# A change to a kernel

A Trainium2 kernel in Tile for eight cores. Each change is traced through the code before it is run; then its result is given, and at the end why.

## The inputs

From the reference program:

~~~python
kernel_name = 'mk_seq_postln_d1_jaxref_r8_03d467'
~~~

The reference program's inputs, by name, type and shape, before any split over the cores:

~~~text
L0_attn_x: bfloat16 [1, 2048, 128]
L0_attn_W_in: bfloat16 [784, 128]
L0_attn_dt_W: bfloat16 [16, 16]
L0_attn_dt_b: bfloat16 [16]
L0_attn_A_log: bfloat16 [16]
L0_attn_D_param: bfloat16 [16]
L0_attn_W_out: bfloat16 [128, 128]
L0_attn_norm_w: bfloat16 [128]
L0_ffn_keys: bfloat16 [16, 128]
L0_ffn_w1: bfloat16 [16, 512, 128]
L0_ffn_b1: bfloat16 [16, 512]
L0_ffn_w2: bfloat16 [16, 128, 512]
L0_ffn_b2: bfloat16 [16, 128]
L0_ffn_rw: bfloat16 [16, 128]
L0_ffn_rb: bfloat16 [16]
~~~

## The kernel

This version passes the check below.

~~~python
import math
import numpy as np
import ml_dtypes
from concourse import mybir
import concourse.bass as bass
BF = mybir.dt.bfloat16
F32 = mybir.dt.float32
ACTF = mybir.ActivationFunctionType
ALU = mybir.AluOpType
AX = mybir.AxisListType
SH = ("core_a", "core_b", "hbm")
def input_shard_spec():
    return {
        "L0_attn_x": (None, SH, None),
        "L0_ffn_w1": (SH, None, None),
        "L0_ffn_w2": (SH, None, None),
        "L0_ffn_b1": (SH, None),
    }
def _consts():
    k = np.arange(128)[:, None]
    t = np.arange(128)[None, :]
    same = (k // 64) == (t // 64)
    i64 = np.arange(64)[None, :]
    ident = (k == t).astype(np.float32)
    tst = (same & (k > t)).astype(np.float32)
    tst128 = (k > t).astype(np.float32)
    ublk = (same & (k <= t)).astype(np.float32)
    cent = ident - 1.0 / 128
    mneg = np.where(i64 < (k % 64), -30000.0, 0.0).astype(np.float32)
    tri = ((k % 64) <= i64).astype(np.float32)
    bd = ((k // 16) == (i64 // 8)).astype(np.float32)
    lo = (k[:, 0] < 64).astype(np.float32)
    on, ze = np.ones(128, np.float32), np.zeros(128, np.float32)
    ind = np.stack([lo, on, on, on, ze, ze, ze, lo, on, lo], 1)
    cb = np.concatenate([tst, tst128, ublk, cent, mneg, tri, bd, ind], 1).astype(ml_dtypes.bfloat16)
    pres = ident.copy()
    pres[:, 127] = -1.0
    pres[127, :] = 0.0
    nh = np.full((128, 2), -0.5, np.float32)
    cf = np.concatenate([ident, pres, nh], 1).astype(np.float32)
    return cb, cf
def kernel(tc, ins, outs):
    nc = tc.nc
    V, S, P, T = nc.vector, nc.scalar, nc.gpsimd, nc.tensor
    x_d, win_d, dtw_d = ins["L0_attn_x"], ins["L0_attn_W_in"], ins["L0_attn_dt_W"]
    cb_np, cf_np = _consts()
    cb_d = nc.inline_tensor(cb_np, name="cbk")
    cf_d = nc.inline_tensor(cf_np, name="cfk")
    G = [list(range(8))]
    pid = V.partition_id()
    C128 = 1.0 / math.sqrt(128.0)
    with tc.sbuf_pool(name="sb", bufs=1) as sb, tc.psum_pool(name="ps", bufs=1) as ps, \
            tc.sbuf_pool(name="sh", bufs=12) as shp, tc.manual_schedule():
        def st(shape, dt, name):
            return sb.tile(shape, dt, name=name)
        def bk(k, dt=F32):
            return ps.tile([128, 512 if dt == F32 else 1024], dt, name="b%d" % k, tag="b%d" % k)
        xb = st([128, 2, 128], BF, "xb")
        wn = st([128, 6, 128], BF, "wn")
        wl = st([16, 128], BF, "wl")
        dtw = st([16, 16], BF, "dtw")
        cb = st([128, 714], BF, "cb")
        cf = st([128, 258], F32, "cf")
        wo = st([128, 128], BF, "wo")
        dtb = st([1, 16], BF, "dtb")
        ad = st([1, 32], BF, "ad")
        nw = st([128, 1], BF, "nw")
        keys = st([16, 128], BF, "keys")
        rw = st([16, 128], BF, "rw")
        rb = st([16, 1], BF, "rb")
        b2 = st([16, 128], BF, "b2")
        w1n = st([128, 2, 512], BF, "w1n")
        w2n = st([128, 2, 512], BF, "w2n")
        b1 = st([128, 2, 4], BF, "b1")
        ident = st([128, 128], BF, "ident")
        ones = st([128, 512], BF, "ones")
        wall = st([128, 2, 8, 1024], BF, "wall")
        wmine = st([128, 2, 1024], BF, "wmine")
        rx = st([128, 9, 18], F32, "rx")
        tx = st([128, 18], F32, "tx")
        gout = st([128, 2, 8, 128], BF, "gout")
        fin = st([128, 256], BF, "fin")
        u1 = st([128, 2, 132], F32, "u1")
        acc = st([128, 2, 132], F32, "acc")
        xpf = st([128, 2, 128], F32, "xpf")
        wTe = st([128, 256], BF, "wTe")
        wTo = st([128, 256], BF, "wTo")
        nc.sync.dma_start(out=xb[:], in_=x_d[0].rearrange("(t p) d -> p t d", p=128))
        nc.sync.dma_start(out=dtw[:], in_=dtw_d[:, :])
        nc.sync.dma_start(out=wl[:], in_=win_d[768:784])
        nc.sync.dma_start(out=wn[:, 0:4], in_=win_d[0:512].rearrange("(t p) d -> p t d", p=128))
        V.memset(ones[:], 1.0)
        P.dma_start(out=dtb[:], in_=ins["L0_attn_dt_b"][:].unsqueeze(0))
        P.dma_start(out=ad[:, 0:16], in_=ins["L0_attn_A_log"][:].unsqueeze(0))
        P.memset(ident[:], 0.0)
        P.affine_select(out=ident[:], in_=ident[:], compare_op=ALU.not_equal, fill=1.0, base=0, pattern=[[-1, 128]], channel_multiplier=1)
        P.dma_start(out=ad[:, 16:32], in_=ins["L0_attn_D_param"][:].unsqueeze(0))
        nc.sync.dma_start(out=keys[:], in_=ins["L0_ffn_keys"][:, :])
        nc.sync.dma_start(out=rw[:], in_=ins["L0_ffn_rw"][:, :])
        nc.sync.dma_start(out=wn[:, 4:6], in_=win_d[512:768].rearrange("(t p) d -> p t d", p=128))
        nc.sync.dma_start(out=cb[:], in_=cb_d[:, :])
        nc.sync.dma_start(out=w1n[:], in_=ins["L0_ffn_w1"].rearrange("e (p t) d -> p e (t d)", p=128))
        nc.sync.dma_start(out=b1[:], in_=ins["L0_ffn_b1"].rearrange("e (p t) -> p e t", p=128))
        nc.sync.dma_start(out=w2n[:], in_=ins["L0_ffn_w2"].rearrange("e d f -> d e f"))
        nc.sync.dma_start(out=nw[:], in_=ins["L0_attn_norm_w"][:].unsqueeze(1))
        nc.sync.dma_start(out=wo[:], in_=ins["L0_attn_W_out"][:, :])
        nc.sync.dma_start(out=rb[:], in_=ins["L0_ffn_rb"][:].unsqueeze(1))
        nc.sync.dma_start(out=cf[:], in_=cf_d[:, :])
        nc.sync.dma_start(out=b2[:], in_=ins["L0_ffn_b2"][:, :])
        S.preload_act_table_set("natural_log_exp_and_others")
        tst, tst128, ublk, cent = (cb[:, 128 * j:128 * (j + 1)] for j in range(4))
        mneg, tri, bdm = (cb[:, 512 + 64 * j:512 + 64 * (j + 1)] for j in range(3))
        ind = [cb[:, 704 + 5 * t:709 + 5 * t] for t in range(2)]
        identf, pres = cf[:, 0:128], cf[:, 128:256]
        nhalf = cf[:, 256:258]
        V.memset(wTe[:], 0.0)
        V.memset(wTo[:], 0.0)
        V.memset(rx[:, 0, :], 0.0)
        step = st([128, 17], F32, "step")
        V.memset(step[:, 0:9], 1.0)
        V.memset(step[:, 9:17], 0.0)
        before = st([128, 9], F32, "before")
        after = st([128, 9], F32, "after")
        V.tensor_copy(before[:], step[:, bass.ds(8 - pid, 9)])
        V.tensor_scalar(after[:], before[:], -1.0, 1.0, ALU.mult, ALU.add)
        V.memset(u1[:, :, 128:129], math.sqrt(128e-5))
        epsr = st([1, 2], BF, "epsr")
        e_hi = float(ml_dtypes.bfloat16(math.sqrt(128e-6) * (1 - 2.0 ** -8)))
        V.memset(epsr[:, 0:1], e_hi)
        V.memset(epsr[:, 1:2], math.sqrt(128e-6 - e_hi * e_hi))
        V.memset(xpf[:, :, 127:128], 1.0)
        def busy(t_, n, w=128):
            for _ in range(n):
                T.matmul(t_[:, 0:w], ones[:, 0:128], ones[:, 0:w], start=True, stop=True)
        scr = bk(6)
        busy(scr, 4, 512)
        xt2 = bk(2, BF)
        T.transpose(xt2[:16, 0:16], dtw[:], ident[:16, :16])
        dtwT = st([16, 16], BF, "dtwT")
        V.tensor_copy(dtwT[:], xt2[:16, 0:16])
        xt = bk(0, BF)
        for t in range(2):
            T.transpose(xt[:, 128 * t:128 * (t + 1)], xb[:, t, :], ident[:])
        xT = st([128, 256], BF, "xT")
        V.tensor_copy(xT[:], xt[:, 0:256])
        dp = bk(3)
        T.matmul(dp[:, 0:16], wl[:], dtwT[:], start=True, stop=True)
        wdt = st([128, 16], BF, "wdt")
        V.tensor_copy(wdt[:], dp[:, 0:16])
        cctx = tc.collective(replica_groups=G, shared_outs=[wall[:], rx[:], gout[:]], sems=8)
        cc = cctx.__enter__()
        dp = bk(7)
        dtp = dp[:, 0:32]
        bc = bk(4)
        sk = dict(skip_group_check=True)
        busy(scr, 1)
        T.matmul(dtp, ones[0:1, 0:128], dtb[:].unsqueeze(1).to_broadcast([1, 2, 16]), start=True, stop=False, **sk)
        busy(scr, 1)
        for t in range(2):
            T.matmul(dtp[:, 16 * t:16 * t + 16], xT[:, 128 * t:128 * t + 128], wdt[:], start=False, stop=(t == 1), **sk)
        na = st([128, 32], F32, "na")
        S.activation(na[:], dtp, ACTF.Abs)
        ee = st([128, 32], F32, "ee")
        S.activation(ee[:], na[:], ACTF.Exp, scale=-1.0)
        ll = st([128, 32], F32, "ll")
        S.activation(ll[:], ee[:], ACTF.Ln, bias=1.0)
        w0p = bk(5, BF)
        for j in range(4):
            T.transpose(w0p[:, 128 * j:128 * (j + 1)], wn[:, j, :], ident[:])
        busy(scr, 4)
        T.matmul(bc[:, 0:32], ones[0:1, 0:128], ad[:], start=True, stop=True)
        wT = st([128, 512], BF, "wT")
        posA = st([128, 16], F32, "posA")
        S.activation(posA[:], bc[:, 0:16], ACTF.Exp)
        dt = st([128, 32], F32, "dt")
        V.scalar_tensor_tensor(dt[:], dtp, 0.0, ll[:], ALU.max, ALU.add)
        V.tensor_copy(wT[:], w0p[:, 0:512])
        dA = st([128, 2, 16], BF, "dA")
        V.scalar_tensor_tensor(dA[:], dt[:].rearrange("p (t h) -> p t h", t=2), -1.0,
                               posA[:].unsqueeze(1).to_broadcast([128, 2, 16]), ALU.mult, ALU.mult)
        dAf = dA[:].rearrange("p t h -> p (t h)")
        Db = st([128, 16], F32, "Db")
        S.copy(Db[:], bc[:, 16:32])
        ksq = st([16, 128], F32, "ksq")
        nk = st([16, 1], F32, "nk")
        S.activation(ksq[:], keys[:], ACTF.Square, accum_out=nk[:])
        busy(scr, 3)
        nat = [bk(1), bk(2)]
        bnat = st([128, 2, 256], BF, "bnat")
        o1 = bk(4)
        T.matmul(nat[0][:], xT[:, 0:128], wT[:], start=True, stop=True)
        T.matmul(o1[:, 0:16], tst128, dA[:, 0], start=True, stop=False)
        T.matmul(o1[:, 0:16], ones[:, 0:128], dA[:, 1], start=False, stop=True)
        T.matmul(o1[:, 16:48], tst128, dAf, start=True, stop=True)
        T.matmul(o1[:, 48:80], tst, dAf, start=True, stop=True)
        T.matmul(nat[1][:], xT[:, 128:256], wT[:], start=True, stop=True)
        k2 = st([16, 128], F32, "k2")
        k3 = st([16, 128], F32, "k3")
        P.tensor_tensor(k2[:], keys[:], keys[:], ALU.add)
        P.tensor_tensor(k2[:], k2[:], rw[:], ALU.add)
        P.tensor_scalar(k3[:], k2[:], k2[:, 127:128], None, ALU.subtract)
        dAr = st([128, 2, 16, 16], BF, "dAr")
        for t in range(2):
            P.tensor_copy(dAr[:, t], dA[:, t, :].unsqueeze(2).to_broadcast([128, 16, 16]))
        def rep(t, g):
            return dAr[:, t, 8 * g:8 * g + 8, :].rearrange("p h n -> p (h n)")
        w1p = bk(6, BF)
        for j in range(2):
            T.transpose(w1p[:, 128 * j:128 * (j + 1)], wn[:, 4 + j, :], ident[:])
        cwv = w1p[:, 0:256].rearrange("p (h n) -> p h n", n=16)
        wev = wTe[:].rearrange("p (h n) -> p h n", n=16)
        wov = wTo[:].rearrange("p (h n) -> p h n", n=16)
        dp2 = bk(7)
        for g in range(2):
            for t in range(2):
                T.matmul(dp2[:, 5 * g:5 * g + 5], rep(t, g), ind[t], start=(t == 0), stop=(t == 1))
        clp = bk(3)
        for g in range(2):
            for t in range(2):
                T.matmul(clp[:, 256 * g + 128 * t:256 * g + 128 * t + 128], rep(t, g), ublk, start=True, stop=True)
        de = st([128, 5, 16], F32, "de")
        S.activation(de[:].rearrange("p v h -> p (v h)"), o1[:, 0:80], ACTF.Exp)
        S.copy(bnat[:, 1], nat[1][:, 256:512])
        dec = st([128, 2, 5], F32, "dec")
        dpv = dp2[:, 0:10].rearrange("p (g c) -> p g c", g=2)
        S.activation(tx[:, 0:2], dpv[:, :, 3], ACTF.Exp)
        S.activation(dec[:], dpv, ACTF.Exp)
        R = st([128, 2, 4, 4, 64], BF, "R")
        def mkR(eng, t, a):
            hd = dA[:, t, :].rearrange("p (g a r) -> p a g r", g=2, a=4)[:, a]
            eng.tensor_tensor(R[:, t, a].rearrange("p (g r) i -> p g r i", g=2), tri.unsqueeze(1).unsqueeze(1).to_broadcast([128, 2, 2, 64]),
                              hd.unsqueeze(3).to_broadcast([128, 2, 2, 64]), ALU.mult)
        mkR(V, 0, 0)
        V.tensor_copy(bnat[:, 0], nat[0][:, 256:512])
        for a in range(3):
            mkR(P, 1, a)
        w127 = [st([128, 4], BF, f"w127{e}") for e in range(2)]
        w1v = [w1n[:, e].rearrange("p (t d) -> p t d", t=4) for e in range(2)]
        for e in range(2):
            P.tensor_scalar(w127[e][:], w1v[e][:, :, 127], -1.0, None, ALU.mult)
            P.tensor_copy(w1v[e][:, :, 127], b1[:, e])
        sc = st([128, 5, 16], F32, "sc")
        dtv = dt[:].rearrange("p (t h) -> p t h", t=2)
        V.tensor_tensor(sc[:, 0:1], de[:, 0:1], dtv[:, 0:1], ALU.mult)
        V.tensor_tensor(sc[:, 1:5].rearrange("p (s t) h -> p s t h", s=2), de[:, 1:5].rearrange("p (s t) h -> p s t h", s=2),
                        dtv.unsqueeze(1).to_broadcast([128, 2, 2, 16]), ALU.mult)
        wx = [st([128, 128], BF, f"wx{j}") for j in range(5)]
        def mkwx(eng, out, src, scal):
            eng.tensor_tensor(out.rearrange("p (h q) -> p h q", h=16), src.rearrange("p (h q) -> p h q", h=16),
                              scal.unsqueeze(2).to_broadcast([128, 16, 8]), ALU.mult)
        mkwx(V, wx[0][:], nat[0][:, 0:128], sc[:, 0])
        mkwx(V, wx[2][:], nat[1][:, 0:128], sc[:, 2])
        el = st([128, 2, 256], BF, "el")
        S.activation(el[:].rearrange("p g t -> p (g t)"), clp[:], ACTF.Exp)
        scr = bk(5)
        busy(scr, 4)
        sp = bk(0)
        for g in range(2):
            for i, (t, v) in enumerate([(0, 0), (1, 2)]):
                T.matmul(sp[:, 64 * g:64 * g + 64], bnat[:, t, 128 * g:128 * g + 128], wx[v][:, 64 * g:64 * g + 64], start=(i == 0), stop=(i == 1))
        V.tensor_copy(wev[:, 0::2], cwv[:, 0::2])
        V.tensor_copy(wov[:, 1::2], cwv[:, 1::2])
        wTc = st([128, 256], BF, "wTc")
        tm = st([128, 2, 64], F32, "tm")
        V.tensor_tensor(tm[:], sp[:, 0:128].rearrange("p (g c) -> p g c", g=2), bdm.unsqueeze(1).to_broadcast([128, 2, 64]), ALU.mult)
        V.tensor_reduce(tx[:, 2:18].rearrange("p (g q) -> p g q", g=2), tm[:].rearrange("p g (h q) -> p g q h", h=8), axis=AX.X, op=ALU.add)
        n1 = cc.remote_dma_broadcast_einops(rx[:, 1:9, :], tx[:], remote_sem=cc.sems[1], repeat="R p f -> S p R f")
        cc.wait_inc(cc.sems[1], n1, acquire=[rx[:]])
        sk = dict(skip_group_check=True)
        bt = st([128, 2, 256], BF, "bt")
        cm = st([128, 2, 2, 256], BF, "cm")
        xz = st([128, 2, 256], BF, "xz")
        wx0 = st([128, 2, 128], BF, "wx0")
        wTD = st([128, 128], BF, "wTD")
        clo = st([128, 2, 256], BF, "clo")
        cco = st([128, 2, 256], BF, "cco")
        hb = st([128, 4, 2, 64], BF, "hb")
        Sx, Ls, cbs = [], [], {}
        def decay(a, k):
            d = bk(k)
            T.matmul(d[:], ident[:], mneg.unsqueeze(1).to_broadcast([128, 8, 64]), start=True, stop=False)
            for t in range(2):
                T.matmul(d[:, 256 * t:256 * t + 256], tst, R[:, t, a].rearrange("p h i -> p (h i)"), start=False, stop=(t == 1))
            return d
        def decay_exp(a, d):
            L = st([128, 512], BF, f"L{a}")
            S.activation(L[:], d[:], ACTF.Exp)
            Ls.append(L)
        def scores(a, k):
            d = bk(k)
            for t in range(2):
                for c in range(2):
                    for g in range(2):
                        tok = 128 * t + 64 * c
                        T.matmul(d[64 * c:64 * c + 64, 256 * t + 128 * g:256 * t + 128 * g + 128],
                                 bt[32 * a:32 * a + 32, g, tok:tok + 64], cm[32 * a:32 * a + 32, :, g, tok:tok + 64],
                                 start=True, stop=True)
            cbs[a] = d
        def smul(a):
            s_ = st([128, 512], BF, f"S{a}")
            V.tensor_tensor(s_[:], cbs[a][:], Ls[a][:], ALU.mult)
            Sx.append(s_)
        def prep_w1(e, k):
            hw = bk(k)
            for t in range(4):
                T.matmul(hw[:, 128 * t:128 * t + 128], w1v[e][:, t], ident[:], start=True, stop=False, **sk)
                T.matmul(hw[0:127, 128 * t:128 * t + 128], w127[e][:, t:t + 1].to_broadcast([128, 127]), ident[:], start=False, stop=True, **sk)
            return hw
        def prep_w2(e, k):
            hw = bk(k)
            for t in range(4):
                T.matmul(hw[:, 128 * t:128 * t + 128], w2n[:, e, t:512:4], cent, start=True, stop=True)
            return hw
        def prep_out(e, u, hw):
            S.copy(wmine[:, e, 512 * u:512 * u + 512], hw[:])
        def send(e, u):
            f = slice(512 * u, 512 * u + 512)
            sem = cc.sems[2 + 2 * e + u]
            n = cc.remote_dma_broadcast_einops(wall[:, e, :, f], wmine[:, e, f], remote_sem=sem, repeat="R p f -> S p R f")
            cc.wait_inc(sem, n, acquire=[wall[:, e, :, f]])
        bp = bk(4)
        for g in range(2):
            T.matmul(bp[:, 256 * g:256 * g + 256], wT[:, 256 + 128 * g:256 + 128 * g + 128], xT[:], start=True, stop=True)
        S.copy(bt[:].rearrange("p g t -> p (g t)"), bp[:])
        d0 = decay(0, 3)
        cq = [bk(6), bk(7)]
        for q, w_ in enumerate([wTe, wTo]):
            for g in range(2):
                T.matmul(cq[q][:, 256 * g:256 * g + 256], w_[:, 128 * g:128 * g + 128], xT[:], start=True, stop=True)
            S.copy(cm[:, q].rearrange("p g t -> p (g t)"), cq[q][:])
        V.tensor_copy(wTc[:], w1p[:, 0:256])
        mkR(V, 0, 1)
        mkwx(V, wx[1][:], nat[0][:, 0:128], sc[:, 1])
        mkwx(V, wx[3][:], nat[0][:, 0:128], sc[:, 3])
        mkwx(V, wx[4][:], nat[1][:, 0:128], sc[:, 4])
        for t in range(2):
            S.copy(xz[:, t], nat[t][:, 0:256])
        mkR(V, 0, 2)
        mkR(P, 1, 3)
        mkR(P, 0, 3)
        sa = st([128, 2, 8, 9], F32, "sa")
        sT = st([128, 16, 9], F32, "sT")
        sH = st([128, 16, 9], F32, "sH")
        am = st([128, 2, 9], F32, "am")
        P.tensor_tensor(am[:], rx[:, :, 0:2].rearrange("p r g -> p g r"), before[:].unsqueeze(1).to_broadcast([128, 2, 9]), ALU.mult)
        P.tensor_tensor(am[:], am[:], after[:].unsqueeze(1).to_broadcast([128, 2, 9]), ALU.add)
        P.tensor_copy(sa[:], am[:].unsqueeze(2).to_broadcast([128, 2, 8, 9]))
        P.tensor_tensor(sT[:], rx[:, :, 2:18].rearrange("p q c -> p c q"), before[:].unsqueeze(1).to_broadcast([128, 16, 9]), ALU.mult)
        zc = st([128, 2, 128], BF, "zc")
        wp = prep_w1(0, 4)
        lp = bk(5)
        for g in range(2):
            gs = slice(64 * g, 64 * g + 64)
            T.matmul(lp[:, 128 + 64 * g:192 + 64 * g], bnat[:, 0, 128 * g:128 * g + 128], wx[1][:, gs], start=True, stop=True)
        for g in range(2):
            gs = slice(64 * g, 64 * g + 64)
            T.matmul(lp[:, 64 * g:64 + 64 * g], bnat[0:64, 0, 128 * g:128 * g + 128], wx[3][0:64, gs], start=True, stop=True)
            T.matmul(lp[:, 256 + 64 * g:320 + 64 * g], bnat[0:64, 1, 128 * g:128 * g + 128], wx[4][0:64, gs], start=True, stop=True)
        cfull = bk(0)
        for g in range(2):
            T.matmul(cfull[:, 256 * g:256 * g + 256], wTc[:, 128 * g:128 * g + 128], xT[:], start=True, stop=True)
        V.tensor_tensor(hb[:, 0:3].rearrange("p c g q -> p (c g) q"), lp[:, 0:384].rearrange("p (k q) -> p k q", q=64),
                        bdm.unsqueeze(1).to_broadcast([128, 6, 64]), ALU.mult)
        prep_out(0, 0, wp)
        send(0, 0)
        mkwx(P, wTD[:], wT[:, 0:128], Db[:])
        for t in range(2):
            mkwx(P, wx0[:, t], xz[:, t, 0:128], dtv[:, t])
        decay_exp(0, d0)
        d1 = decay(1, 6)
        decay_exp(1, d1)
        scores(1, 7)
        scores(0, 4)
        V.tensor_tensor(clo[:].rearrange("p g t -> p (g t)"), cfull[:], el[:].rearrange("p g t -> p (g t)"), ALU.mult)
        V.tensor_scalar(zc[:], xz[:, :, 128:256], -80.0, None, ALU.max)
        d2 = decay(2, 1)
        decay_exp(2, d2)
        scores(2, 2)
        d3 = decay(3, 3)
        V.tensor_tensor_scan(sH[:].rearrange("p c q -> p (c q)"), sa[:].rearrange("p g c q -> p (g c q)"), sT[:].rearrange("p c q -> p (c q)"), 0.0, ALU.mult, ALU.add)
        smul(0)
        scores(3, 4)
        th = st([128, 2, 128], F32, "th")
        S.activation(th[:], zc[:], ACTF.Exp, scale=-1.0)
        decay_exp(3, d3)
        S.activation(th[:], th[:], ACTF.Ln, bias=1.0)
        S.activation(th[:], th[:], ACTF.Exp, scale=-1.0)
        P.tensor_copy(cco[:, :, 0:64], clo[:, :, 0:64])
        for g in range(2):
            P.tensor_tensor(cco[:, g, 64:256].rearrange("p (c i) -> p c i", c=3), clo[:, g, 64:256].rearrange("p (c i) -> p c i", c=3),
                            dec[:, g, 0:3].unsqueeze(2).to_broadcast([128, 3, 64]), ALU.mult)
        nwf = st([128, 1], F32, "nwf")
        P.tensor_copy(nwf[:], nw[:])
        P.tensor_tensor(k3[:, 127:128], rb[:], nk[:], ALU.subtract)
        for g in range(2):
            V.scalar_tensor_tensor(hb[:, 3, g], hb[:, 1, g], dec[:, g, 4:5], hb[:, 2, g], ALU.mult, ALU.add)
        hin = st([128, 2, 64], BF, "hin")
        V.tensor_tensor(hin[:].rearrange("p g (h q) -> p g h q", h=8), bdm.rearrange("p (h q) -> p h q", h=8).unsqueeze(1).to_broadcast([128, 2, 8, 8]),
                        sH[:, :, 8].rearrange("p (g q) -> p g q", g=2).unsqueeze(2).to_broadcast([128, 2, 8, 8]), ALU.mult)
        smul(1)
        smul(2)
        smul(3)
        sz = st([128, 2, 128], F32, "sz")
        for t in range(2):
            P.tensor_tensor(sz[:, t], th[:, t], xz[:, t, 128:256], ALU.mult)
        yp = [bk(5), bk(0)]
        def skip(t):
            T.matmul(yp[t][:, 128:130], ones[0:1, 0:128], epsr[:], start=True, stop=True, **sk)
            T.matmul(yp[t][:, 0:128], xT[:, 128 * t:128 * t + 128], wTD[:], start=True, stop=False, **sk)
            for c in range(max(1, 2 * t), 2 * t + 2):
                q = c % 2
                for g in range(2):
                    T.matmul(yp[t][64 * q:64 * q + 64, 64 * g:64 * g + 64], clo[:, g, 64 * c:64 * c + 64], hb[:, [0, 1, 3][c - 1], g, :],
                             start=False, stop=False, **sk)
        def carry(t):
            for g in range(2):
                T.matmul(yp[t][:, 64 * g:64 * g + 64], cco[:, g, 128 * t:128 * t + 128], hin[:, g, :], start=False, stop=False, **sk)
        def intra(t, a):
            for q in range(2):
                for g in range(2):
                    for r in range(2):
                        h = 8 * g + 2 * a + r
                        off = 256 * t + 128 * g + 64 * r
                        T.matmul(yp[t][64 * q:64 * q + 64, 8 * h:8 * h + 8],
                                 Sx[a][64 * q:64 * q + 64, off:off + 64], wx0[64 * q:64 * q + 64, t, 8 * h:8 * h + 8],
                                 start=False, stop=(a == 3 and q == 1 and g == 1 and r == 1), **sk)
        y2 = st([128, 2, 128], BF, "y2")
        yT = st([128, 2, 128], BF, "yT")
        sq = st([128, 2, 132], F32, "sq")
        ms = st([128, 2], F32, "ms")
        rr = st([128, 2], F32, "rr")
        ss = st([128, 2], F32, "ss")
        rs = st([128, 2], F32, "rs")
        xfb = st([128, 256], BF, "xfb")
        xff = st([128, 256], F32, "xff")
        kT = st([128, 16], F32, "kT")
        def ysq(t):
            S.activation(sq[:, t, 0:130], yp[t][:, 0:130], ACTF.Square, scale=C128, accum_out=ms[:, t:t + 1])
            P.tensor_tensor(rr[:, t:t + 1], ms[:, t:t + 1], nhalf[:, 0:1], ALU.pow)
        def ygate(t):
            V.tensor_tensor(y2[:, t], yp[t][:, 0:128], sz[:, t], ALU.mult)
        ao = {}
        xfp = {}
        def ytr(t):
            yt = bk(3 + t, BF)
            T.transpose(yt[:, 0:128], y2[:, t], ident[:])
            V.tensor_copy(yT[:, t], yt[:, 0:128])
        def proj(t):
            ao[t] = bk(2 - t)
            T.matmul(ao[t][:, 0:128], yT[:, t], woT[:], start=True, stop=True)
        def ln1(t):
            V.scalar_tensor_tensor(u1[:, t, 0:128], ao[t][:, 0:128], rr[:, t:t + 1], xc[:, t], ALU.mult, ALU.add)
            V.scalar_tensor_tensor(sq[:, t, 0:129], u1[:, t, 0:129], 1.0 / 128, u1[:, t, 0:129], ALU.mult, ALU.mult, accum_out=ss[:, t:t + 1])
            P.tensor_tensor(rs[:, t:t + 1], ss[:, t:t + 1], nhalf[:, 0:1], ALU.pow)
        def ln1x(t):
            V.tensor_scalar(xpf[:, t, 0:127], u1[:, t, 0:127], rs[:, t:t + 1], None, ALU.mult)
            xfp[t] = bk(3 + t)
            T.transpose(xfp[t][:, 0:128], xpf[:, t], identf)
        wp = prep_w2(0, 1)
        prep_out(0, 1, wp)
        send(0, 1)
        skip(0)
        intra(0, 0)
        intra(0, 1)
        carry(0)
        intra(0, 2)
        intra(0, 3)
        wxp = bk(6)
        T.matmul(wxp[:, 0:128], wo[:], cent, start=True, stop=True)
        for t in range(2):
            T.matmul(wxp[:, 128 + 128 * t:256 + 128 * t], xT[:, 128 * t:128 * t + 128], cent, start=True, stop=True)
        T.transpose(wxp[:, 384:400], k3[:], identf[:16, :16])
        ysq(0)
        ygate(0)
        woT = st([128, 128], BF, "woT")
        V.tensor_scalar(woT[:], wxp[:, 0:128], nwf[:], None, ALU.mult)
        xc = st([128, 2, 128], F32, "xc")
        S.copy(xc[:].rearrange("p t d -> p (t d)"), wxp[:, 128:384])
        S.copy(kT[:], wxp[:, 384:400])
        S.preload_act_table_set("gelu_and_others")
        ytr(0)
        skip(1)
        proj(0)
        for a in range(4):
            intra(1, a)
            if a == 1:
                carry(1)
        wp = prep_w1(1, 6)
        ln1(0)
        ygate(1)
        ysq(1)
        prep_out(1, 0, wp)
        ln1x(0)
        ytr(1)
        V.tensor_copy(xfb[:, 0:128], xfp[0][:, 0:128])
        S.copy(xff[:, 0:128], xfp[0][:, 0:128])
        wp = prep_w2(1, 5)
        proj(1)
        prep_out(1, 1, wp)
        ln1(1)
        send(1, 0)
        send(1, 1)
        units = [(h, r, j) for h in range(2) for j in range(2) for r in range(8)]
        NU = len(units)
        AHEAD = 9
        DONE0 = 23
        hid = {}
        def mm1p(i):
            s, r, j = units[i]
            hp = bk([1, 2, 6, 3, 4][i % 5])
            for t in range(4):
                T.matmul(hp[:, 128 * t:128 * t + 128], wall[:, s, r, 128 * t:128 * t + 128], xfb[:, 128 * j:128 * j + 128], start=True, stop=True)
            hid[i] = (shp.tile([128, 512], BF, name="hs"), hp)
        def mm1a(i):
            S.activation(hid[i][0][:], hid[i][1][:], ACTF.Gelu)
        def mm1(i):
            mm1p(i)
            mm1a(i)
        gate = st([128, 2, 16], F32, "gate")
        ops = {}
        def mm2p(i):
            s, r, j = units[i]
            if i < 4:
                op = ops[0][0] if i else bk(0)
                f = 128 * i
            else:
                op, f = bk([5, 0][i % 2]), 0
            for t in range(4):
                T.matmul(op[:, f:f + 128], hid[i][0][:, 128 * t:128 * t + 128], wall[:, s, r, 512 + 128 * t:512 + 128 * t + 128], start=(t == 0), stop=(t == 3))
            ops[i] = (op, f)
        def mm2v(i):
            s, r, j = units[i]
            e = 2 * r + s
            op, f = ops[i]
            if i in (0, 8):
                V.tensor_scalar(acc[:, j, 0:128], op[:, f:f + 128], gate[:, j, e:e + 1], None, ALU.mult)
            else:
                V.scalar_tensor_tensor(acc[:, j, 0:128], op[:, f:f + 128], gate[:, j, e:e + 1], acc[:, j, 0:128], ALU.mult, ALU.add)
        def mm2(i):
            mm2p(i)
            mm2v(i)
        lg_ps = bk(7)
        m8 = st([128, 2, 8], F32, "m8")
        lz = st([128, 2, 16], F32, "lz")
        tg = st([128, 2, 16], F32, "tg")
        mk = st([128, 2, 16], F32, "mk")
        den = st([128, 2, 16], F32, "den")
        num = st([128, 2, 16], F32, "num")
        rec = st([128, 2, 16], F32, "rec")
        gb = st([128, 2, 16], BF, "gb")
        gsum = st([128, 2], F32, "gsum")
        def logits(j):
            T.matmul(lg_ps[:, 16 * j:16 * j + 16], xff[:, 128 * j:128 * j + 128], kT[:], start=True, stop=True)
        def route_a(j):
            lg = lg_ps[:, 16 * j:16 * j + 16]
            V.max(m8[:, j], lg)
            V.tensor_tensor(lz[:, j], lg, m8[:, j, 0:1].to_broadcast([128, 16]), ALU.subtract)
            V.tensor_tensor(mk[:, j], lg, m8[:, j, 3:4].to_broadcast([128, 16]), ALU.is_ge)
            S.activation(tg[:, j], lz[:, j], ACTF.Tanh, scale=0.5)
        def route_b(j):
            V.tensor_scalar(den[:, j], tg[:, j], -1.0, 1.0, ALU.mult, ALU.add)
            V.reciprocal(rec[:, j], den[:, j])
            V.scalar_tensor_tensor(num[:, j], tg[:, j], 1.0, mk[:, j], ALU.add, ALU.mult)
            V.tensor_tensor(gate[:, j], num[:, j], rec[:, j], ALU.mult)
        def route_c(j):
            V.tensor_copy(gb[:, j], gate[:, j])
            V.tensor_reduce(gsum[:, j:j + 1], gate[:, j], axis=AX.X, op=ALU.add)
            V.tensor_scalar(acc[:, j, 128:129], gsum[:, j:j + 1], math.sqrt(128e-5), None, ALU.mult)
        b2m = st([16, 1], F32, "b2m")
        b2c = st([16, 128], BF, "b2c")
        V.tensor_reduce(b2m[:], b2[:], axis=AX.X, op=ALU.add)
        V.tensor_scalar(b2m[:], b2m[:], 1.0 / 128, None, ALU.mult)
        V.tensor_scalar(b2c[:], b2[:], b2m[:], None, ALU.subtract)
        gT = st([16, 256], BF, "gT")
        mm1p(0)
        logits(0)
        mm1p(1)
        mm1a(0)
        route_a(0)
        mm1a(1)
        ln1x(1)
        V.tensor_copy(xfb[:, 128:256], xfp[1][:, 0:128])
        S.copy(xff[:, 128:256], xfp[1][:, 0:128])
        mm1(2)
        route_b(0)
        mm1(3)
        logits(1)
        mm1(4)
        route_a(1)
        mm1(5)
        route_b(1)
        for i in range(6, AHEAD):
            mm1(i)
        for j in range(2):
            route_c(j)
        s2 = st([128, 2], F32, "s2")
        rs2 = st([128, 2], F32, "rs2")
        def ln_square(j):
            V.scalar_tensor_tensor(sq[:, j, 0:129], acc[:, j, 0:129], 1.0 / 128, acc[:, j, 0:129], ALU.mult, ALU.mult, accum_out=s2[:, j:j + 1])
            P.tensor_tensor(rs2[:, j:j + 1], s2[:, j:j + 1], nhalf[:, 0:1], ALU.pow)
        def ln_out(j):
            V.tensor_scalar(fin[:, 128 * j:128 * j + 128], acc[:, j, 0:128], rs2[:, j:j + 1], None, ALU.mult)
            n = cc.remote_dma_broadcast_einops(gout[:, j], fin[:, 128 * j:128 * j + 128], remote_sem=cc.sems[6 + j], repeat="R p f -> S p R f")
            cc.wait_inc(cc.sems[6 + j], n, acquire=[gout[:, j]])
            nc.sync.dma_start(out=outs[0][0].rearrange("(r t p) d -> p t r d", r=8, p=128)[:, j], in_=gout[:, j])
        for i in range(NU):
            mm2p(i)
            if i >= 3:
                for k in ([0, 1, 2, 3] if i == 3 else [i]):
                    mm2v(k)
            if i == 5:
                gtp = bk(7, BF)
                for j in range(2):
                    T.transpose(gtp[:16, 128 * j:128 * j + 128], gb[:, j, :], ident[:])
                V.tensor_copy(gT[:], gtp[:16, 0:256])
            if i == 8:
                r_ps = bk(7)
                for j in range(2):
                    T.matmul(r_ps[:, 128 * j:128 * j + 128], xff[:, 128 * j:128 * j + 128], pres, start=True, stop=True)
                    T.matmul(r_ps[:, 256 + 128 * j:384 + 128 * j], gT[:, 128 * j:128 * j + 128], b2c[:], start=True, stop=True)
            if i in (10, 12):
                j = (i - 10) // 2
                V.tensor_tensor(acc[:, j, 0:128], r_ps[:, 256 + 128 * j:384 + 128 * j], acc[:, j, 0:128], ALU.add)
                V.scalar_tensor_tensor(acc[:, j, 0:128], r_ps[:, 128 * j:128 * j + 128], gsum[:, j:j + 1], acc[:, j, 0:128], ALU.mult, ALU.add)
            if i + AHEAD < NU:
                mm1(i + AHEAD)
            if i == DONE0:
                ln_square(0)
            if i == DONE0 + 2:
                ln_out(0)
        ln_square(1)
        ln_out(1)
        cctx.__exit__(None, None, None)
~~~

## The check

Each version is built for the chip and then run in the instruction-level simulator with its race detector on. The run must end, and the outputs must be finite and agree with the reference within bounds. A version can fail by a data race, a semaphore race, a deadlock, NaN or inf, wrong values, a read of memory that it has not written, or a refusal by the build. The simulator fills memory that was never written with NaN and refuses most reads of bytes that still belong to an earlier tile. Tile gives a tile its slot at its first write; tiles of one tag take their slots in the order in which the code first writes them, while other ready work may be reordered; a deadlock over slots is found when the kernel is built.

## Change 1, to the kernel above

~~~diff
--- before.py
+++ after.py
@@ -463,12 +463,12 @@
         intra(0, 0)
         intra(0, 1)
         carry(0)
-        intra(0, 2)
-        intra(0, 3)
         wxp = bk(6)
         T.matmul(wxp[:, 0:128], wo[:], cent, start=True, stop=True)
         for t in range(2):
             T.matmul(wxp[:, 128 + 128 * t:256 + 128 * t], xT[:, 128 * t:128 * t + 128], cent, start=True, stop=True)
+        intra(0, 2)
+        intra(0, 3)
         T.transpose(wxp[:, 384:400], k3[:], identf[:16, :16])
         ysq(0)
         ygate(0)
@@ -497,17 +497,16 @@
         wp = prep_w2(1, 5)
         proj(1)
         prep_out(1, 1, wp)
-        ln1(1)
         send(1, 0)
         send(1, 1)
         units = [(h, r, j) for h in range(2) for j in range(2) for r in range(8)]
         NU = len(units)
-        AHEAD = 9
+        AHEAD = 4
         DONE0 = 23
         hid = {}
         def mm1p(i):
             s, r, j = units[i]
-            hp = bk([1, 2, 6, 3, 4][i % 5])
+            hp = bk([2, 6, 1, 3, 4][i % 5])
             for t in range(4):
                 T.matmul(hp[:, 128 * t:128 * t + 128], wall[:, s, r, 128 * t:128 * t + 128], xfb[:, 128 * j:128 * j + 128], start=True, stop=True)
             hid[i] = (shp.tile([128, 512], BF, name="hs"), hp)
@@ -520,11 +519,7 @@
         ops = {}
         def mm2p(i):
             s, r, j = units[i]
-            if i < 4:
-                op = ops[0][0] if i else bk(0)
-                f = 128 * i
-            else:
-                op, f = bk([5, 0][i % 2]), 0
+            op, f = bk([5, 0][i % 2]), 0
             for t in range(4):
                 T.matmul(op[:, f:f + 128], hid[i][0][:, 128 * t:128 * t + 128], wall[:, s, r, 512 + 128 * t:512 + 128 * t + 128], start=(t == 0), stop=(t == 3))
             ops[i] = (op, f)
@@ -578,21 +573,13 @@
         mm1a(0)
         route_a(0)
         mm1a(1)
+        ln1(1)
+        mm1(2)
+        route_b(0)
         ln1x(1)
+        mm1(3)
         V.tensor_copy(xfb[:, 128:256], xfp[1][:, 0:128])
         S.copy(xff[:, 128:256], xfp[1][:, 0:128])
-        mm1(2)
-        route_b(0)
-        mm1(3)
-        logits(1)
-        mm1(4)
-        route_a(1)
-        mm1(5)
-        route_b(1)
-        for i in range(6, AHEAD):
-            mm1(i)
-        for j in range(2):
-            route_c(j)
         s2 = st([128, 2], F32, "s2")
         rs2 = st([128, 2], F32, "rs2")
         def ln_square(j):
@@ -605,22 +592,30 @@
             nc.sync.dma_start(out=outs[0][0].rearrange("(r t p) d -> p t r d", r=8, p=128)[:, j], in_=gout[:, j])
         for i in range(NU):
             mm2p(i)
-            if i >= 3:
-                for k in ([0, 1, 2, 3] if i == 3 else [i]):
-                    mm2v(k)
-            if i == 5:
+            mm2v(i)
+            if i == 0:
+                logits(1)
+            if i == 1:
+                route_a(1)
+            if i == 2:
+                route_b(1)
+            if i in (3, 4):
+                route_c(i - 3)
+            if i == 6:
                 gtp = bk(7, BF)
                 for j in range(2):
                     T.transpose(gtp[:16, 128 * j:128 * j + 128], gb[:, j, :], ident[:])
                 V.tensor_copy(gT[:], gtp[:16, 0:256])
-            if i == 8:
+            if i == 9:
                 r_ps = bk(7)
                 for j in range(2):
                     T.matmul(r_ps[:, 128 * j:128 * j + 128], xff[:, 128 * j:128 * j + 128], pres, start=True, stop=True)
                     T.matmul(r_ps[:, 256 + 128 * j:384 + 128 * j], gT[:, 128 * j:128 * j + 128], b2c[:], start=True, stop=True)
-            if i in (10, 12):
-                j = (i - 10) // 2
+            if i in (11, 13):
+                j = (i - 11) // 2
                 V.tensor_tensor(acc[:, j, 0:128], r_ps[:, 256 + 128 * j:384 + 128 * j], acc[:, j, 0:128], ALU.add)
+            if i in (12, 14):
+                j = (i - 12) // 2
                 V.scalar_tensor_tensor(acc[:, j, 0:128], r_ps[:, 128 * j:128 * j + 128], gsum[:, j:j + 1], acc[:, j, 0:128], ALU.mult, ALU.add)
             if i + AHEAD < NU:
                 mm1(i + AHEAD)
~~~

### Trace

**Step 1. Hunks in order.**
- Hunk 1: `wxp = bk(6)` and its three matmuls move ahead of `intra(0, 2)` and `intra(0, 3)`. Touches banks 6 and 5.
- Hunk 2: `ln1(1)` leaves its place before the sends (bank 1, `u1`, `sq`, `ss`, `rs`). `AHEAD` goes from 9 to 4. `mm1p` banks become `[2, 6, 1, 3, 4]`.
- Hunk 3: `mm2p` drops the shared bank 0 for i < 4 and uses `[5, 0][i % 2]` always.
- Hunk 4: `ln1(1)`, `mm1(2)`, `route_b(0)`, `ln1x(1)`, `mm1(3)` in a new order. `logits(1)`, `route_a(1)`, `route_b(1)`, `route_c` and `mm1(4..8)` leave the prologue.
- Hunk 5: these routing calls enter the loop at i = 0..4. `gtp` moves to 6, `r_ps` to 9, and the acc corrections to 11..14.

**Step 2. Hunk 1, bank 6.** Does `wxp` meet a live tile? The prior tag-b6 tile is `d1 = decay(1, 6)`, last read by `decay_exp(1, d1)`, written far earlier. `cent`, `wo` and `xT` are loaded or written before. The accumulation in `yp[0]` is open in bank 5 while `wxp` issues `start=True` in bank 6. The Trainium skill's PSUM page says `first_mm` clears bits only in the bank that holds the output, so the `yp[0]` sums survive. A group check on such interleaving is met already by `busy(scr, 1)`, issued without `sk` in another bank between the opening matmul of `dtp` and its accumulating ones. `k3` column 127 is written on P before the transpose, whose place does not change relative to that write.

**Step 3. Banks of the first `mm1p` calls.**
- `mm1p(0)`: bank 2. The prior tile is `ao[0] = bk(2 - 0)`, read by `ln1(0)` before.
- `mm1p(1)`: bank 6. The prior tile is `wp = prep_w1(1, 6)`, read by `prep_out(1, 0, wp)` before.
- `mm1p(2)`: bank 1. The prior tile is `ao[1]`, whose only reader is `ln1(1)`.

The question is whether `mm1(2)` could take bank 1 before the reader is written. The new order is `mm1a(1)`, `ln1(1)`, `mm1(2)`, so the release precedes the claim. With the old bank list, `mm1p(0)` would have claimed bank 1 ahead of the moved `ln1(1)`; the permuted list removes that.

**Step 4. Banks 3 and 4.** `mm1(3)` takes bank 3, where `xfp[0]` was last read by `S.copy(xff[:, 0:128], ...)` and the V copy, both earlier. `ln1x(1)` puts `xfp[1]` in bank 4 after `ytr(1)`'s `yt` was copied out. `xfp[1]` is read by `V.tensor_copy(xfb[:, 128:256], ...)` and `S.copy(xff[:, 128:256], ...)` before the loop. The next b4 claim is `mm1(4)`, at the end of trip 0, after both.

**Step 5. Queue cycles in the prologue.** PE runs mm1p(0), logits(0), mm1p(1), mm1p(2), the `xfp[1]` transpose, mm1p(3). mm1p(2) needs V's `ln1(1)`, which needs `proj(1)` (PE, earlier) and `rr[:, 1]` from P after `ysq(1)`. The transpose needs V's `xpf`, which needs `rs[:, 1]` from P. V's order is route_a(0), ln1(1), route_b(0), ln1x(1), copy. route_b(0) needs the tanh on S, which sits after gelu 0 and before gelu 1. Every dependence points to an instruction written earlier, so no cycle forms.

**Step 6. `ln1(1)` behind the sends.** Its pow on P now follows `send(1, 0)` and `send(1, 1)`. Could a wait hold P against it? Which queue carries `wait_inc` is not printed. Even on P, both sends need `prep_out(1, 0)` and `prep_out(1, 1)`, which depend on `prep_w1`/`prep_w2`, not on `ln1(1)` or on any peer's `ln1(1)`. All peers therefore send and the waits are met. The semaphores (4 and 5 for e = 1) and counts are untouched.

**Step 7. Coverage and slots of `mm1`.** Explicit calls give 0, 1, 2, 3; the loop gives i + 4 for i = 0..27, that is 4..31. Each unit appears once. Trip 0: mm1(4), bank 4. Trip 1: mm1(5), bank 2, last read by gelu 0. Trip 10: mm1(14), bank 4, last read by gelu 9. Trip 27: mm1(31), bank 6, last read by gelu 26. At most five `hs` tiles are live of 12. Units 0..7 have j = 0 and 8..15 have j = 1; the first use of `xfb[:, 128:256]` is mm1(8) at trip 4, after its write.

**Step 8. `mm2p` banks.** Trip 0: bank 5, prior tile `prep_w2(1, 5)`, read by `prep_out(1, 1, wp)`. Trip 1: bank 0, prior tile `yp[1]`, read by `ygate(1)` and `ysq(1)`. Trip 2: bank 5 again, after `mm2v(0)` was written in trip 0. `ops[i]` always has f = 0, so writer and reader agree. The removed `ops[0][0]` sharing has no remaining user.

**Step 9. Gates and acc.** `mm2v(0)` reads `gate[:, 0]`, written by `route_b(0)` before the loop, and initialises `acc[:, 0]`. `mm2v(8)` reads `gate[:, 1]`, written by `route_b(1)` at trip 2, and initialises `acc[:, 1]`. `route_a(1)` at trip 1 follows `logits(1)` at trip 0, which reads `xff[:, 128:256]` and `kT`, both written. `route_c` at 3 and 4 writes `gb`, `gsum` and acc column 128, disjoint from 0:128.

**Step 10. Bank 7.** `lg_ps` is last read by V in `route_a(1)` at trip 1. `gtp` at 6 reads `gb` from trips 3 and 4, and is copied to `gT` at once. `r_ps` at 9 reads `gT`, `b2c` and `xff`. Its readers are at 11 and 12 for j = 0, and at 13 and 14 for j = 1. Could an initialising `mm2v` erase a correction? Those are at 0 and 8, both before 11. Each half receives one bias term and one `gsum` term, as before.

**Step 11. Tail.** j = 0 ends at unit 23, so `ln_square(0)` sees all 16 experts, both corrections and column 128. `ln_square(1)` follows trip 31. `fin`, `gout` and sems 6 and 7 are unchanged.

**Step 12. Weighing.** No fault emerges. The riskiest new access is `ln1(1)` reading `ao[1]` in bank 1 after the expert stage has begun; `mm1(2)`, written directly after `ln1(1)`, is the first to reclaim that bank. The arithmetic is only reordered in the sums for acc. The forecast is a pass.

Verdict before the run: it passes the check (chance of passing: 94 in 100).

### Result

The version passed the check.

## Why change 1 passed

A near version deadlocked:

~~~text
concourse.bass_interp.DeadlockException: Deadlock detected!
Tile b1_639 (needed by I-640, InstMatmult from kernel.py::511) is waiting for a slot of tag 'b1' (without tag= or offset=, a tile's tag is its name) of pool 'ps' (bufs=1); all of that tag's slots are held by b1_615.
If the tiles on a line above must be live at the same time, raise bufs= for their tag or give some of them another tag.
Core 0, ins I-641, InstMatmult from kernel.py::511 deadlocked waiting for instruction I-640, InstMatmult from kernel.py::511 to start in instruction I-641
[cut]
~~~

From that version to this one:

~~~diff
--- before.py
+++ after.py
@@ -507,5 +507,5 @@
         def mm1p(i):
             s, r, j = units[i]
-            hp = bk([1, 2, 6, 3, 4][i % 5])
+            hp = bk([2, 6, 1, 3, 4][i % 5])
             for t in range(4):
                 T.matmul(hp[:, 128 * t:128 * t + 128], wall[:, s, r, 128 * t:128 * t + 128], xfb[:, 128 * j:128 * j + 128], start=True, stop=True)
~~~

The fragile place is the delayed `ln1(1)`. It is the only reader of `ao[1] = bk(2 - 1)`, so bank 1 stays held until it runs, and tag `b1` has one slot.

The near version kept `[1, 2, 6, 3, 4]`, so `mm1p(0)` claimed bank 1. The message says `b1_639`, needed by matmul I-640, waits for a slot that `b1_615` holds. By the diff's line numbers, line 511 is the matmul of `mm1p`; with the old list `mm1p(0)` is the first call to claim `b1`, and the tile of that tag before it is `ao[1]`. Under `tc.manual_schedule()` that closes a loop: `ln1(1)` stands on V after `route_a(0)`, which reads `logits(0)`, and that matmul stands on PE behind `mm1p(0)`.

This version's `[2, 6, 1, 3, 4]` gives `mm1p(0)` bank 2, last read by `ln1(0)`, and `mm1p(1)` bank 6, last read by `prep_out(1, 0, wp)`. Bank 1 goes to `mm1(2)`, written directly after `ln1(1)`, so its wait can be met. The starting kernel used the old list safely because `ln1(1)` was written before the sends and so before `mm1p(0)`.

The deciding rule comes from the code (`bufs=1`, one tag per bank) and the message: a new tile needs the old tile's slot released, and the releasing reader must not depend on work queued behind the new tile's write.

On a chip. No chip run of this version is shown, and a pass in the simulator leaves that open.

The trace in hindsight. The forecast was right. Step 3 decided it: it named `ln1(1)` as the sole reader of `ao[1]` and said the old list would have claimed bank 1 too early. Step 5 supplied the queue orders; the loop they rule out is the one that fits the near version's message. Recounted banks, trips, units and the semaphores of steps 3 to 11 agree with the code. 

Step 6 left open which queue carries `wait_inc`. By default it executes nothing and holds no engine, so it cannot hold the P instruction in `ln1(1)`. The pass also settles the acceptance of the moved `wxp` matmuls.

To carry over. When the last reader of a single-slot PSUM tile is moved later, list every claim of that bank now written before the reader. Then check whether the reader waits, through its own engine's queue, on work queued behind such a claim.
